# A change to a kernel

A Trainium2 kernel in raw Bass. Each change is traced through the code before it is run; then its result is given, and at the end why.

## The inputs

The reference program's inputs, by name, type and shape:

~~~text
x: float32 [3125, 256]
src: int32 [50000]
dst: int32 [50000]
L0_gnn_W: float32 [256, 256]
L0_gnn_att_src: float32 [8, 32]
L0_gnn_att_dst: float32 [8, 32]
L0_gnn_bias: float32 [256]
L0_gnn_gamma: float32 [256]
L0_gnn_beta: float32 [256]
L0_ffn_router_w: float32 [8, 256]
L0_ffn_w1: float32 [8, 682, 256]
L0_ffn_w2: float32 [8, 256, 682]
L0_ffn_w3: float32 [8, 682, 256]
L1_gnn_W: float32 [256, 256]
L1_gnn_b: float32 [256]
L1_ffn_W_fx: float32 [256, 512]
L1_ffn_b_fx: float32 [512]
L1_ffn_W_x: float32 [256, 512]
L1_ffn_b_x: float32 [512]
L1_ffn_W_slice: float32 [64, 64]
L1_ffn_b_slice: float32 [64]
L1_ffn_W_q: float32 [64, 64]
L1_ffn_W_k: float32 [64, 64]
L1_ffn_W_v: float32 [64, 64]
L1_ffn_W_out: float32 [512, 256]
L1_ffn_b_out: float32 [256]
L1_ffn_temperature: float32 [1, 8, 1, 1]
~~~

## The kernel

This version passes the check below. Parts that the changes do not touch are left out, as marked.

~~~python
from contextlib import ExitStack
import numpy as np
import concourse.bass as bass
from concourse import mybir
F32 = mybir.dt.float32
F32R = mybir.dt.float32r
I32 = mybir.dt.int32
U32 = mybir.dt.uint32
ALU = mybir.AluOpType
ACT = mybir.ActivationFunctionType
AX = mybir.AxisListType.X
N, C, E = 3125, 256, 50000
# ... lines 13 to 15 left out
H, D = 8, 32
EP = 128
ET = 392
SB = 14
NB = ET // SB
Q, J = 98, 4
XW = C + H
RW = C + 2 * H
NO_ROW = ET * EP
NO_CHAIN = ET
BIG = 3e38
EPS = 1e-5
class Steps:
    def __init__(self, sem):
        self.sem, self.n, self.turn = sem, 0, None
    def __call__(self, eng, ins):
        ins.then_inc(self.sem, 1)
        self.n += 1
        eng.wait_ge(self.sem, self.n if self.turn is None else self.turn * self.k + self.n)
    def loop(self, turn, k):
        self.turn, self.k, self.first = turn, k, self.n
    def end(self, turns):
        assert self.n - self.first == self.k, (self.n - self.first, self.k)
        self.n, self.turn = self.first + self.k * turns, None
class Kernel:
    def __init__(self, nc, ctx, out, arrays):
        self.nc, self.ctx, self.out, self.a = nc, ctx, out, arrays
        self.opened = None
        self.steps = {e: Steps(self.sem(f"{e}_steps")) for e in ("pe", "act", "dve", "pool")}
# ... lines 45 to 68 left out
    k.ps = [k.ctx.enter_context(k.nc.psum_tensor(f"bank{i}", [128, 512], F32)) for i in range(8)]
    k.ident = k.sb("ident", [128, 128])
    k.ones = k.sb("ones", [128, 128])
    k.lane = k.sb("lane", [128, EP])
# ... lines 73 to 103 left out
    k.fwd_e = k.sb("fwd_e", [EP, ET], F32, ctx)
    k.bwd_e = k.sb("bwd_e", [EP, ET], F32, ctx)
    k.seat_e = k.sb("seat_e", [EP, ET], F32, ctx)
# ... lines 107 to 113 left out
def first_phase(k):
    nc, st = k.nc, k.steps
    ctx = ExitStack()
    with ctx:
# ... lines 118 to 120 left out
        same = sb("same", [Q, J * EP + 1])
# ... lines 122 to 125 left out
        before = sb("before", [P, NT])
# ... lines 127 to 131 left out
        start, end, last = sb("start", [P, NT]), sb("end", [P, NT]), sb("last", [P, NT])
        last_i, has, t0, t1 = sb("last_i", [P, NT], I32), sb("has", [P, NT]), sb("t0", [P, NT]), sb("t1", [P, NT])
# ... lines 134 to 146 left out
        mark = sb("mark", [1, 1])
# ... lines 148 to 151 left out
        projected, taken, out_done = k.sem("projected"), k.sem("p_taken"), k.sem("p_out_done")
# ... lines 153 to 159 left out
        turned = k.sem("turned")
# ... lines 161 to 171 left out
        def _(sp):
# ... lines 173 to 182 left out
            for i in range(NT // TB):
                sp.wait_ge(taken, (i + 2) * TB)
# ... lines 185 to 197 left out
        def _(act):
# ... lines 199 to 211 left out
            def store(i):
                act.wait_ge(taken, (i + 2) * TB)
                move(act, xh_rows[:, i * TB:(i + 1) * TB, :], k.xh[:, i * TB:(i + 1) * TB, 0:XW], out_done)
            for i in range(NT // TB):
                for s in range(TB):
                    act.wait_ge(xt_turned, i * TB + s + 1 + TB)
                    act.wait_ge(projected, i * TB + s + 1)
                    nc.scalar.copy(xt[:, s, :, :].rearrange("p a n -> p (a n)"), k.ps[s % 3][:, 0:2 * P]).then_inc(xt_made, 1)
# ... lines 220 to 223 left out
        def _(pool):
# ... lines 225 to 238 left out
            nc.gpsimd.memset(bias[:, C:RW], 0.0).then_inc(bias_tail, 1)
# ... lines 240 to 249 left out
            for t in range(NT):
                pool.indirect_dma_start(out=windows[:, t, :], out_offset=None, in_=k.dst_pad.rearrange("(a b) -> a b", b=EP),
                                        in_offset=bass.IndirectOffsetOnAxis(ap=tiles_i[:, t:t + 1], axis=0)).then_inc(windows_in, 16)
        @block.tensor
        def _(pe):
            pe.wait_ge(edges_f, 4)
            pe.wait_ge(consts, 1)
            for b, t in enumerate((dstq, srcq, same, same, seat)):
# ... lines 258 to 260 left out
                last_mm.then_inc(turned, 1)
            pe.wait_ge(ends_b, 1)
            nc.tensor.matmul(k.ps[6][:, 0:ET], k.ident[:, 0:1].to_broadcast([128, 128]), k.dst_e[:, :], start=True, stop=True).then_inc(turned, 1)
            nc.tensor.matmul(k.ps[5][:, 0:ET], k.ident[:, EP - 1:EP].to_broadcast([128, 128]), k.dst_e[:, :], start=True, stop=True).then_inc(turned, 1)
# ... lines 265 to 268 left out
            for i in range(NT // TB):
# ... lines 270 to 276 left out
                for s in range(TB):
                    pe.wait_ge(xt_made, i * TB + s + 1 + TB)
                    pe.wait_ge(taken, i * TB + s + 1)
# ... lines 280 to 283 left out
            nc.tensor.transpose(k.ps[0][0:NT, 0:P], start[:, :], k.ident[0:P, 0:P]).then_inc(starts_turned, 1)
            pe.wait_ge(ends_in, 16)
            nc.tensor.transpose(k.ps[1][0:P, 0:NT], end_t[:, :], k.ident[0:NT, 0:NT]).then_inc(ends_turned, 1)
        @block.vector
        def _(dve):
# ... lines 289 to 301 left out
            v.tensor_scalar(same[:, :], same[:, :], -1.0, BIG, ALU.add, ALU.mult).then_inc(edges_f, 2)
            for b, t in enumerate((k.dst_e, k.src_e, k.fwd_e, k.bwd_e, k.seat_e)):
                dve.wait_ge(turned, b + 1)
# ... lines 305 to 308 left out
            dve.wait_ge(turned, 7)
# ... lines 310 to 320 left out
            dve.sem_inc(taken, TB)
# ... lines 322 to 336 left out
            def take_body(i):
                for s in range(TB):
                    dve.wait_ge(projected, i * TB + s + 1 + TB)
                    v.tensor_tensor(tile_of(k.xh, i * TB + s), k.ps[3 + s][0:P, 0:RW], bias[:, :], ALU.add).then_inc(taken, 1)
# ... lines 341 to 350 left out
            me(dve, v.memset(mark[:, :], 0.0))
# ... lines 352 to 357 left out
            me(dve, v.tensor_tensor(k.deg[:, :], end[:, :], start[:, :], ALU.subtract))
            v.tensor_scalar(has[:, :], k.deg[:, :], 0.0, None, ALU.is_gt)
            me(dve, v.tensor_scalar(last[:, :], end[:, :], -1.0, 0.0, ALU.add, ALU.max))
            me(dve, v.tensor_copy(last_i[:, :], last[:, :]))
            me(dve, v.tensor_single_scalar(tile_i[:, :], last_i[:, :], 7, ALU.logical_shift_right))
            me(dve, v.tensor_copy(tile[:, :], tile_i[:, :]))
            v.tensor_scalar(t0[:, :], last[:, :], -float(NO_ROW), None, ALU.add)
            me(dve, v.scalar_tensor_tensor(out=t1[:, :], in0=tile[:, :], scalar=float(EP), in1=start[:, :],
                                           op0=ALU.mult, op1=ALU.is_gt))
            v.tensor_tensor(t0[:, :], t0[:, :], has[:, :], ALU.mult)
            me(dve, v.tensor_tensor(t1[:, :], t1[:, :], has[:, :], ALU.mult))
            v.tensor_scalar(k.main_row[:, :], t0[:, :], float(NO_ROW), None, ALU.add)
            me(dve, v.tensor_scalar(tile[:, :], tile[:, :], -1.0 - NO_CHAIN, None, ALU.add))
            me(dve, v.tensor_tensor(t1[:, :], t1[:, :], tile[:, :], ALU.mult))
            v.tensor_scalar(k.chain_row[:, :], t1[:, :], float(NO_CHAIN), None, ALU.add)
            me(dve, v.tensor_scalar(t0[:, :], start[:, :], -float(NO_ROW + 1), None, ALU.add))
            me(dve, v.tensor_tensor(t0[:, :], t0[:, :], has[:, :], ALU.mult))
            me(dve, v.tensor_scalar(k.start_row[:, :], t0[:, :], float(NO_ROW + 1), None, ALU.add))
# ... lines 376 to 380 left out
def norm_factors(k, dve, deviations, roots):
    v, me = k.nc.vector, k.steps["dve"]
# ... lines 383 to 385 left out
    v.tensor_tensor(var, even, odd, ALU.subtract)
# ... lines 387 to 396 left out
NE, HID = 8, 682
M = 128
NI = (2 * N + NE * (M - 1)) // M
HB = (0, HID // 4 * 2 + 2, HID)
HW = HB[1]
PG = 10
KB = tuple((HB[a] + 128 * b, min(128, HB[a + 1] - HB[a] - 128 * b)) for a in range(2) for b in range(3))
# ... lines 404 to 408 left out
UNIT_GROUPS = 4
# ... lines 410 to 413 left out
class Turned:
    def __init__(self, k, ctx):
# ... lines 416 to 420 left out
        self.cleared, self.turned, self.kept = (k.gather_sem(f"w_{n}") for n in ("cleared", "turned", "kept"))
    def clear(self):
        self.k.nc.vector.memset(self.stage[2][:, :], 0.0).then_inc(self.cleared, 1)
    def load(self, eng, u, e, m):
        raw, a = self.raw[m], self.k.a[("L0_ffn_w1", "L0_ffn_w3", "L0_ffn_w2")[m]]
        full = 128 * (RB - 1)
        if u > 0:
            eng.wait_ge(self.turned, (3 * u - 2 + m) * UNIT_GROUPS)
# ... lines 429 to 439 left out
    def group(self, m, g):
        raw = self.raw[m]
        if m < 2:
            c, blocks = g // 2, range(4) if g % 2 == 0 else range(4, RB)
            rows, at, first = 128, blocks[0] * 128, c * HID
            ins = [(raw[0:min(128, HID - b * 128), b * C + c * 128:b * C + (c + 1) * 128], b * 128 - at, min(128, HID - b * 128)) for b in blocks]
        else:
            blocks = ((0, 1), (2,), (3, 4), (5,))[g]
            rows, at, first = KB[blocks[0]][1], blocks[0] * C, 0
            ins = [(raw[:, c * HID + KB[b][0]:c * HID + KB[b][0] + rows], (b - blocks[0]) * C + c * 128, 128) for b in blocks for c in range(2)]
        width = ins[-1][1] + ins[-1][2]
        return rows, ins, self.stage[m][0:rows, first + at:first + at + width], width
    def turn(self, pe, u, m, g, banks):
        j = (3 * u + m) * UNIT_GROUPS + g
        rows, ins, out, width = self.group(m, g)
        bank = banks[(m * UNIT_GROUPS + g) % len(banks)]
        if g == 0:
            pe.wait_ge(self.come[m], UNIT_LANDS[m] * u + UNIT_LANDS[m])
        if j >= len(banks):
            pe.wait_ge(self.kept, j - len(banks) + 1)
        for x, at, w in ins:
            t = self.k.nc.tensor.transpose(bank[0:rows, at:at + w], x, self.k.ident[0:x.shape[0], 0:x.shape[0]])
        t.then_inc(self.turned, 1)
    def keep(self, act, u, m, g, banks):
        j = (3 * u + m) * UNIT_GROUPS + g
        rows, ins, out, width = self.group(m, g)
        if g == 0 and u > 0:
            act.wait_ge(self.stored[m], 16 * u)
        act.wait_ge(self.turned, j + 1)
        self.k.nc.scalar.copy(out, banks[(m * UNIT_GROUPS + g) % len(banks)][0:rows, 0:width]).then_inc(self.kept, 1)
def spread_phase(k):
    nc, st = k.nc, k.steps
    ctx = ExitStack()
    with ctx:
# ... lines 474 to 479 left out
        w, banks = k.turned, k.ps[4:8]
        starts_out, sparse_in = k.gather_sem("node_starts_out"), k.sem("sparse_in")
        spread, turned, taken = k.sem("spread"), k.sem("s_turned"), k.sem("s_taken")
# ... lines 483 to 494 left out
        def _(pool):
            for t in range(NT):
                pool.indirect_dma_start(out=k.adst_edge, out_offset=bass.IndirectOffsetOnAxis(ap=k.start_row[:, t:t + 1], axis=0),
                                        in_=k.xh[:, t, XW:RW], in_offset=None, bounds_check=NO_ROW - 1, oob_is_err=False).then_inc(starts_out, 16)
            for j in range(J):
                pool.indirect_dma_start(out=firsts[:, j, :], out_offset=None, in_=k.adst_tab,
                                        in_offset=bass.IndirectOffsetOnAxis(ap=k.tile_dst[:, j:j + 1], axis=0)).then_inc(firsts_in, 16)
            for b in range(HERE):
                for t in range(SB):
                    pool.indirect_dma_start(out=k.slots[b][0][:, t, :], out_offset=None, in_=k.xh_tab,
                                            in_offset=bass.IndirectOffsetOnAxis(ap=k.src_e[:, b * SB + t:b * SB + t + 1], axis=0)).then_inc(k.slots[b][1], 16)
        @block.tensor
        def _(pe):
            for m in range(3):
                for g in range(UNIT_GROUPS):
                    w.turn(pe, 0, m, g, banks)
            pe.wait_ge(spread, H)
            for h in range(H):
                if h >= 4:
                    pe.wait_ge(taken, h - 3)
                for j in range(J):
                    m = nc.tensor.transpose(k.ps[h % 4][:, j * Q:(j + 1) * Q], filled[:, j * EP * H + h:(j + 1) * EP * H:H], k.ident[0:Q, 0:Q])
                m.then_inc(turned, 1)
        @block.scalar
        def _(act):
            act.wait_ge(w.cleared, 1)
            for m in range(3):
                for g in range(UNIT_GROUPS):
                    w.keep(act, 0, m, g, banks)
            for h in range(H):
                act.wait_ge(turned, h + 1)
                nc.scalar.copy(k.adst_e[:, :, h].rearrange("p (q j) -> p j q", j=J), k.ps[h % 4][:, 0:ET].rearrange("p (j q) -> p j q", j=J)).then_inc(taken, 1)
        @block.vector
        def _(dve):
            v = nc.vector
            w.clear()
            st["dve"](dve, v.tensor_tensor(own0[:, :, :], k.xh[:, :, C:C + H], k.xh[:, :, C + H:RW], ALU.add))
            v.scalar_tensor_tensor(out=k.own[:, :, :], in0=own0[:, :, :], scalar=0.2, in1=own0[:, :, :], op0=ALU.mult, op1=ALU.max)
            dve.wait_ge(sparse_in, 16)
            dve.wait_ge(firsts_in, 16 * J)
            st["dve"](dve, v.tensor_copy(sparse[:, :].rearrange("q (j m) -> q j m", j=J)[:, :, 0:H], firsts[:, :, :]))
            for h in range(H):
                v.tensor_tensor_scan(filled[:, h::H], k.cont_q[:, :], sparse[:, h::H], 0.0, ALU.mult, ALU.add).then_inc(spread, 1)
R = 4
HERE = 2
def rows_slots(k, name, width, slots, ctx):
    return [(k.sb(f"{name}_rows{s}", [EP, SB, width], F32, ctx), k.gather_sem(f"{name}_rows_in{s}")) for s in slots]
def edge_phase(k):
    nc, st = k.nc, k.steps
    ctx = ExitStack()
# ... lines 545 to 550 stand in the diff
        sem = lambda n: k.sem(f"gat_{n}")
        same = [sb(f"same{s}", [EP, SB, EP]) for s in range(2)]
        outs = [sb(f"outs{s}", [EP, SB, RW]) for s in range(2)]
        logit0, logit, shifted = (sb(n, [EP, SB, H]) for n in ("logit0", "logit", "shifted"))
        mask8 = sb("mask8", [EP, 2, SB, H])
        masks = sb("masks", [SB * H, 2 * EP])
        maxima = sb("maxima", [SB * H, EP])
        outs_free, lanes, outs_out = sem("outs_free"), sem("lanes"), [sem(f"outs_out{s}") for s in range(2)]
        same_made, mask_made, masks_turned, masks_in = sem("same_made"), sem("mask_made"), sem("masks_turned"), sem("masks_in")
# ... lines 560 to 570 stand in the diff
            sp.sem_inc(outs_free, 2)
            for b in range(NB):
                s = b % 2
                sp.wait_ge(taken, b * SB + SB + BK)
                sp.wait_ge(maxima_in, b + 1)
                sp.dma_start(out_rows[b], outs[s][:, :, :]).then_inc(outs_out[s], 16)
                e, m = b // R, b % R
                if m < 3:
                    w.store(sp, e + 1, e, m)
                    if e < NE - 2:
                        w.load(sp, e + 2, e + 1, m)
                sp.wait_ge(outs_out[s], 16 * (b // 2) + 16)
                sp.sem_inc(outs_free, 1)
            w.all_stored(sp, NE)
        @block.gpsimd
        def _(pool):
            for b in range(HERE, NB):
                if b >= R:
                    pool.wait_ge(sums, b * SB + SB)
                for t in range(SB):
                    pool.indirect_dma_start(out=rows[b % R][:, t, :], out_offset=None, in_=k.xh_tab,
                                            in_offset=bass.IndirectOffsetOnAxis(ap=k.src_e[:, b * SB + t:b * SB + t + 1], axis=0)).then_inc(rows_in[b % R], 16)
        @block.vector
# ... lines 594 to 669 stand in the diff
IB = 7
ITURNS = -(-ITEMS // IB)
ISLOTS = ITURNS * IB
IHALF = ITEMS // 2
GB = 8
GBATCHES = ET // GB
RING = 8
GPAIRS = GB // IP
LAND = 4
class Walk:
    def __init__(self, k, ctx):
        self.k = k
        sb = lambda n, s, d=F32: k.sb(f"walk_{n}", s, d, ctx)
        sem = lambda n: k.sem(f"walk_{n}")
        self.local = sb("local", [128, ISLOTS, IP])
        self.slot, self.node, self.batch = sb("slot", [1, ISLOTS], I32), sb("node", [1, ISLOTS], I32), sb("batch", [1, ISLOTS], I32)
        self.consts, self.lasts, self.reached, self.summed, self.found, self.spread, self.picked, self.laid = (
            sem(n) for n in ("consts", "lasts", "reached", "summed", "found", "spread", "picked", "laid"))
    def scratch(self, ctx):
        sb = lambda n, s, d=F32: self.k.sb(f"walk_{n}", s, d, ctx)
        self.bound, self.pair_row, self.item_row = sb("bound", [NT - 1, 1]), sb("pair_row", [128, PAIRS]), sb("item_row", [128, ISLOTS])
        self.item_col, self.pair_col = sb("item_col", [IHALF, 2]), sb("pair_col", [Q, 2])
        self.past, self.ends, self.trash = sb("past", [NT - 1, PAIRS]), sb("ends", [128, PAIRS]), sb("trash", [IHALF, 2, PAIRS])
        self.at, self.diag = sb("at", [IHALF, 2]), sb("diag", [IHALF, 2, IHALF])
        self.pair, self.tile = sb("pair", [128, ISLOTS]), sb("tile", [128, ISLOTS])
        self.pick, self.pair_i = sb("pick", [Q, 2, ISLOTS]), sb("pair_i", [1, ISLOTS], I32)
    def on_pool(self, pool):
        g = self.k.nc.gpsimd
        iota = lambda out, pattern, base, by: g.iota(out, pattern=pattern, base=base, channel_multiplier=by, allow_small_or_imprecise_dtypes=True)
        iota(self.bound[:, :], [[0, 1]], P, P)
# ... lines 700 to 703 left out
    def on_tensor(self, pe):
        k, t_ = self.k, self.k.nc.tensor
        t_.matmul(k.ps[0][:, 0:ET], k.ident[:, EP - 1:EP].to_broadcast([128, 128]), k.dst_e[:, :], start=True, stop=True).then_inc(self.lasts, 1)
# ... lines 707 to 718 left out
    def on_vector(self, dve):
        k, v, me = self.k, self.k.nc.vector, self.k.steps["dve"]
# ... lines 721 to 729 left out
        for c in range(2):
            m = v.tensor_scalar(self.diag[:, c, :], k.ident[0:IHALF, 0:IHALF], self.at[:, c:c + 1], None, ALU.mult)
# ... lines 732 to 735 left out
        for r in range(2):
            m = v.tensor_scalar(self.pick[:, r, :], self.pair[0:Q, :], self.pair_col[:, r:r + 1], None, ALU.is_equal)
        m.then_inc(self.picked, 1)
        me(dve, v.tensor_tensor(self.tile[:, :], self.item_row[:, :], self.pair[:, :], ALU.subtract))
# ... lines 740 to 750 left out
def sum_phase(k):
    nc, st = k.nc, k.steps
    ctx = ExitStack()
    w = k.walk
    with ctx:
        sb = lambda n, s, d=F32: k.sb(f"sum_{n}", s, d, ctx)
        sem = lambda n: k.sem(f"sum_{n}")
        rows = sb("rows", [EP, RING * GPAIRS, IP, C])
        hot = [sb(f"hot{s}", [EP, IB, IP, P]) for s in range(2)]
        rows_in = [k.gather_sem(f"sum_rows_in{s}") for s in range(RING)]
        landed, hot_made, sums, added, lanes = (sem(n) for n in ("landed", "hot_made", "sums", "added", "lanes"))
        lane = k.ps[IB][:, 0:P]
        block = ctx.enter_context(nc.Block())
        @block.sync
        def _(sp):
            for b in range(GBATCHES):
                sp.wait_ge(rows_in[b % RING], 16 * GB * (b // RING + 1))
                sp.sem_inc(landed, 1)
        @block.gpsimd
        def _(pool):
            for b in range(GBATCHES):
                if b >= RING:
                    pool.wait_ge(sums, GPAIRS * (b - RING) + GPAIRS - 1 + NT)
                for t in range(GB):
                    at = b * GB + t
                    pool.indirect_dma_start(out=rows[:, at // IP % (RING * GPAIRS), at % IP, :], out_offset=None, in_=k.xn_tab,
                                            in_offset=bass.IndirectOffsetOnAxis(ap=k.src_e[:, at:at + 1], axis=0)).then_inc(rows_in[b % RING], 16)
        @block.tensor
        def _(pe):
            for i in range(ITURNS // 2):
                for u in range(2):
                    g = i * 2 + u
                    pe.wait_ge(hot_made, g + 1)
                    for s in range(IB):
                        n = g * IB + s
                        slot = pe.value_load(w.slot[0:1, n:n + 1], min_val=0, max_val=RING * GPAIRS - 1)
                        if s % LAND == 0:
                            last = n + min(LAND, IB - s) - 1
                            pe.wait_ge(landed, pe.value_load(w.batch[0:1, last:last + 1], min_val=1, max_val=GBATCHES))
                        pe.wait_ge(added, n + 1)
                        for c in range(IP):
                            m = nc.tensor.matmul(k.ps[s][0:P, 0:C], hot[u][:, s, c, :], rows[:, bass.ds(slot, 1), c, :].rearrange("p a c -> p (a c)"),
                                                 start=(c == 0), stop=(c == IP - 1))
                        m.then_inc(sums, 1)
        @block.vector
        def _(dve):
            v = nc.vector
            dve.sem_inc(added, IB)
            def mark(g, u):
                v.tensor_tensor(hot[u][:, :, :, :], lane.rearrange("p (a b n) -> p a b n", a=1, b=1).to_broadcast([EP, IB, IP, P]),
                                w.local[:, bass.ds(g * IB, IB), :].rearrange("p i (c n) -> p i c n", n=1).to_broadcast([EP, IB, IP, P]),
                                ALU.is_equal).then_inc(hot_made, 1)
            def add(g, u):
                for s in range(IB):
                    n = g * IB + s
                    node = dve.value_load(w.node[0:1, bass.ds(n, 1)], min_val=0, max_val=NT - 1)
                    dve.wait_ge(sums, n + 1)
                    dve.wait_ge(added, n + IB - 1)
                    into = tile_of(k.sums[(u * IB + s) % 2], node)
                    v.tensor_tensor(into, into, k.ps[s][0:P, 0:C], ALU.add).then_inc(added, 1)
            v.tensor_copy(lane, k.lane[:, 0:P]).then_inc(lanes, 1)
            dve.wait_ge(lanes, 1)
            mark(0, 0)
            for i in range(ITURNS // 2 - 1):
                mark(i * 2 + 1, 1)
                add(i * 2, 0)
                mark(i * 2 + 2, 0)
                add(i * 2 + 1, 1)
            mark(ITURNS - 1, 1)
            add(ITURNS - 2, 0)
            add(ITURNS - 1, 1)
def gather_rows(pool, into, table, row, rows_in):
    for t in range(NT):
        pool.indirect_dma_start(out=into[:, t, :], out_offset=None, in_=table,
                                in_offset=bass.IndirectOffsetOnAxis(ap=row[:, t:t + 1], axis=0)).then_inc(rows_in, 16)
def join_phase(k):
    nc, st = k.nc, k.steps
    ctx = ExitStack()
    BODIES = NT // TB
    w = RW
    with ctx:
# ... lines 832 to 836 left out
        den_t, max_t, den_c, max_c, neg, keep, scale = (sb(n, [H, ET]) for n in ("den_t", "max_t", "den_c", "max_c", "neg", "keep", "scale"))
        xh = sb("xh", [P, NT, C])
        mains, chains = sb("main", [128, NT, RW]), sb("chain", [128, NT, RW])
# ... lines 840 to 846 left out
        lasts_in, turned, drops, factors, spread, scanned, back, rows_made, stored = (
            sem(n) for n in ("lasts_in", "turned", "drops", "factors", "spread", "scanned", "back", "rows_made", "stored"))
# ... lines 849 to 855 left out
        def _(sp):
            sp.dma_start(lasts[:, :, :], k.parts[0:ET * EP, :].rearrange("(q j e) c -> q j e c", q=Q, j=J)[:, :, EP - 1, 0:w]).then_inc(lasts_in, 16)
            for i, name in enumerate(("L0_gnn_gamma", "L0_gnn_beta")):
# ... lines 859 to 867 left out
        def _(pe):
            pe.wait_ge(lasts_in, 16)
            for c in range(2):
                for j in range(J):
                    m = nc.tensor.transpose(k.ps[2 + c][0:H, j * Q:(j + 1) * Q], lasts[:, j, C + c * H:C + (c + 1) * H], k.ident[0:Q, 0:Q])
                m.then_inc(turned, 1)
            for c in range(2):
                for j in range(J):
                    m = nc.tensor.transpose(k.ps[c][:, j * Q:(j + 1) * Q], lasts[:, j, c * 128:(c + 1) * 128], k.ident[0:Q, 0:Q])
                m.then_inc(turned, 1)
# ... lines 878 to 897 left out
        def _(act):
            move(act, xh[:, :, :], k.xh_tab.rearrange("(t p) c -> p t c", p=P)[:, :, 0:C], xh_in)
            act.wait_ge(drops, 1)
            nc.scalar.activation(keep[:, :], keep[:, :], ACT.Exp).then_inc(factors, 1)
            nc.scalar.activation(scale[:, :], scale[:, :], ACT.Exp).then_inc(factors, 1)
            act.wait_ge(vecs_in, 32)
            act.wait_ge(scanned, 3)
            nc.scalar.copy(beta, rowv[:, 1, :]).then_inc(beta_kept, 1)
            act.wait_ge(gaps, 1)
            nc.scalar.activation(early, gap[:, :, :, :], ACT.Exp).then_inc(weights, 1)
            act.wait_ge(gaps, 2)
            nc.scalar.activation(wt[:, :, :, :], gap[:, :, :, :], ACT.Exp).then_inc(weights, 1)
# ... lines 910 to 915 left out
        def _(dve):
# ... lines 917 to 924 left out
            dve.wait_ge(turned, 2)
# ... lines 926 to 930 left out
            v.tensor_tensor(scale[:, :], max_t[:, :], max_c[:, :], ALU.subtract).then_inc(drops, 1)
            lay(den_t, 2, H)
            for c in range(2):
                dve.wait_ge(turned, c + 3)
                lay(last_t[c], c, 128)
            dve.wait_ge(factors, 2)
            v.tensor_tensor(keep[:, :], keep[:, :], k.joins[0:H, :], ALU.mult).then_inc(factors, 1)
            me(dve, v.tensor_tensor(den_t[:, :], den_t[:, :], scale[:, :], ALU.mult))
            v.tensor_tensor_scan(den_c[:, :], keep[:, :], den_t[:, :], 0.0, ALU.mult, ALU.add).then_inc(scanned, 1)
# ... lines 940 to 954 left out
            v.tensor_tensor(gap[:, 1, :, :], k.own[:, :, :], top1[:, :, :], ALU.subtract).then_inc(gaps, 1)
# ... lines 956 to 970 left out
            v.tensor_tensor(gap[:, 1, :, :], m2, top[:, :, :], ALU.subtract).then_inc(gaps, 1)
# ... lines 972 to 986 left out
            for i in range(BODIES):
                feat = main[:, i * TB:(i + 1) * TB, 0:C]
                v.tensor_tensor(feat, feat, over(mean[:, :]), ALU.subtract).then_inc(centred, 1)
# ... lines 990 to 1000 left out
class Turning:
    def __init__(self, k, name, ctx):
# ... lines 1003 to 1005 left out
        self.made, self.turned, self.kept, self.multiplied, self.taken = (
            k.sem(f"{name}_{n}") for n in ("made", "turned", "kept", "multiplied", "taken"))
    def on_tensor(self, pe, multiply):
        pe.sem_inc(self.turned, TB)
        pe.sem_inc(self.multiplied, TB)
        for i in range(NT // TB):
            for s in range(TB):
# ... lines 1013 to 1016 left out
                m.then_inc(self.turned, 1)
            for s in range(TB):
                pe.wait_ge(self.kept, i * TB + s + 1 + TB)
                pe.wait_ge(self.taken, i * TB + s + 1)
                multiply(i, s).then_inc(self.multiplied, 1)
    def on_scalar(self, act):
        act.sem_inc(self.kept, TB)
        for i in range(NT // TB):
            for s in range(TB):
                act.wait_ge(self.turned, i * TB + s + 1 + TB)
                act.wait_ge(self.multiplied, i * TB + s + 1)
                self.k.nc.scalar.copy(self.xt[:, s, :, :].rearrange("p a n -> p (a n)"), self.k.ps[s % 3][:, 0:2 * P]).then_inc(self.kept, 1)
    def on_vector(self, dve, fill, take=None, after=None, take_all=None):
        bodies = NT // TB
        def fill_body(i):
            for s in range(TB):
                dve.wait_ge(self.turned, i * TB + s + 1)
                fill(i * TB + s, s).then_inc(self.made, 1)
        def take_body(i):
            if take_all is not None:
                dve.wait_ge(self.multiplied, i * TB + 2 * TB)
                take_all(i).then_inc(self.taken, TB)
                return
            for s in range(TB):
                dve.wait_ge(self.multiplied, i * TB + s + 1 + TB)
                take(i * TB + s, s).then_inc(self.taken, 1)
            if after is not None:
                dve.wait_ge(self.taken, i * TB + 2 * TB)
                for s in range(TB):
                    after(i * TB + s)
        dve.sem_inc(self.taken, TB)
# ... lines 1048 to 1055 left out
def router_phase(k):
    nc, st = k.nc, k.steps
    ctx = ExitStack()
    with ctx:
# ... lines 1060 to 1067 left out
        both, tot, inc, slot = (sb(n, [P, NT, NE]) for n in ("both", "tot", "inc", "slot"))
        expert, item, lane = sb("expert", [P, NE]), sb("item", [P, NI]), sb("lane", [P, M])
# ... lines 1070 to 1073 left out
        before = sb("before", [P, P])
# ... lines 1075 to 1081 left out
        of_item, turn = sb("of_item", [1, NI]), sb("turn", [1, NI])
        full, rank, sums = sb("full", [1, NE]), sb("rank", [1, NE]), sb("sums", [1, 2, NE])
# ... lines 1084 to 1130 left out
        def _(act):
# ... lines 1132 to 1134 left out
            nc.scalar.activation(prob[:, :, :], prob[:, :, :], ACT.Exp).then_inc(exped, 1)
        @block.vector
        def _(dve):
# ... lines 1138 to 1154 left out
            v.tensor_tensor(prob[:, :, :], prob[:, :, :], wide(peak), ALU.subtract).then_inc(less_peak, 1)
# ... lines 1156 to 1199 left out
            lanes, items, columns = (a.rearrange("p j t -> p (j t)") for a in (lo[:, :, :], hi[:, :, :], column[:, :, :]))
# ... lines 1201 to 1241 left out
def split(k, pool, r):
# ... lines 1243 to 1245 left out
    k.nc.gpsimd.tensor_tensor(low, raw, high, ALU.subtract).then_inc(k.w_split, 1)
def experts_phase(k):
# ... lines 1248 to 1250 left out
    with ctx:
# ... lines 1252 to 1268 left out
        HH = [HB[a + 1] - HB[a] for a in range(2)]
# ... lines 1270 to 1272 left out
        def _(sp):
            for r in range(1, NE):
                sp.wait_ge(k.w_split, r)
                e = sp.value_load(k.load_expert[0:1, r:r + 1], min_val=0, max_val=NE - 1)
                sp.dma_start(k.staged[:, :], k.w_tab[bass.ds(e, 1), :, :].rearrange("a p w -> (a p) w")).then_inc(k.staged_in, 16)
# ... lines 1278 to 1281 left out
        def _(pool):
            for i in range(NI):
                if i >= X:
                    pool.wait_ge(x_in[i % X], 16 * (i // X))
                pool.indirect_dma_start(out=x[:, i, :], out_offset=None, in_=k.xn_tab,
                                        in_offset=bass.IndirectOffsetOnAxis(ap=k.slot_token[:, i:i + 1], axis=0)).then_inc(x_in[i % X], 16)
# ... lines 1288 to 1292 left out
        def steps(start, item, finish):
# ... lines 1294 to 1298 left out
        def _(pe):
# ... lines 1300 to 1311 left out
            def go_up(i, s, a, slot):
                pe.wait_ge(x_kept, i + 2)
                pe.wait_ge(h_made, 2 * i + a + 1)
                for m, bank in enumerate((UP[a], GATE[a])):
                    n = 0
                    for c in range(2):
                        for px, pw in PRODUCTS:
                            last = nc.tensor.matmul(bank[:, 0:HH[a]], xt[s][px][:, c, :], part(slot, up_at(m, pw, c) + HB[a], 128, HH[a]),
                                                    start=(n == 0), stop=(n == 5))
                            n += 1
                last.then_inc(up, 1)
            def turn_h(n, a):
                pe.wait_ge(h_made, n + 3)
                pe.wait_ge(h_kept, n + 1)
                for b in range(3):
                    rows = KB[3 * a + b][1]
                    m = nc.tensor.transpose(TH[0:rows, b * M:(b + 1) * M], h[a][:, b * 128:b * 128 + rows], k.ident[:, :])
                m.then_inc(h_turned, 1)
            def go_down(i, s, a, slot):
# ... lines 1331 to 1334 left out
                for b in range(3):
                    rows = KB[3 * a + b][1]
# ... lines 1337 to 1369 left out
        def _(act):
            act.sem_inc(y_kept, 2)
            rows = k.y_tab.rearrange("(i p) c -> i p c", p=M)
            def keep_x(i, s):
                act.wait_ge(x_turned, i + 1)
                act.wait_ge(up, 2 * i)
                nc.scalar.copy(xt[s][0][:, :, :].rearrange("p a m -> p (a m)"), TURN[:, 0:2 * M]).then_inc(x_high, 1)
# ... lines 1377 to 1380 left out
            def keep_h(n, a):
# ... lines 1382 to 1384 left out
                nc.scalar.copy(ht[a][0][0:TAIL[a], 2, :], TH[0:TAIL[a], 2 * M:3 * M]).then_inc(h_high, 1)
            def keep_y(i, s):
# ... lines 1387 to 1389 left out
                nc.scalar.copy(y[s][:, :], DOWN[s][:, 0:C]).then_inc(y_kept, 1)
                act.wait_ge(y_kept, i + 3)
                act.dma_start(rows[i], y[s][:, :]).then_inc(y_out[s], 16)
# ... lines 1393 to 1514 left out
HD = 64
# ... lines 1516 to 1616 left out
def attention_phase(k):
    nc, st = k.nc, k.steps
    ctx = ExitStack()
    with ctx:
# ... lines 1621 to 1626 left out
        logit = sb("logit", [P, TB, H, HD])
# ... lines 1628 to 1636 left out
        made, turned, kept, logits, biased, peaked, less, exped, summed, weighed, w_turned, w_kept, added = (
# ... lines 1638 to 1648 left out
        def _(sp):
            rows = k.out.rearrange("(t p) c -> p t c", p=P)
# ... lines 1651 to 1655 left out
        def _(pool):
# ... lines 1657 to 1663 left out
            def weigh(t, s):
                pool.wait_ge(summed, t + 1)
                g.tensor_tensor(logit[:, s, :, :], logit[:, s, :, :], total[:, s, :].rearrange("p (h a) -> p h a", a=1).to_broadcast([P, H, HD]), ALU.mult).then_inc(weighed, 1)
# ... lines 1667 to 1674 left out
        def _(pe):
            t_ = nc.tensor
            pe.wait_ge(xones, 2)
            def turn(t, s):
                pe.wait_ge(made, t + 1)
                pe.wait_ge(kept, t + 1)
                for c in range(2):
                    m = t_.transpose(T[:, c * P:(c + 1) * P], xn[:, s, c * 128:(c + 1) * 128], k.ident[0:P, 0:P])
                m.then_inc(turned, 1)
# ... lines 1684 to 1758 left out
        def _(act):
# ... lines 1760 to 1763 left out
            def keep(t, s):
                act.wait_ge(turned, t + 1)
                a_.copy(xt[:, s, :, :].rearrange("p a n -> p (a n)"), T[:, 0:2 * P]).then_inc(kept, 1)
# ... lines 1767 to 1789 left out
        def _(dve):
# ... lines 1791 to 1841 left out
            for d in range(2):
                rows = slice(64 * d, 64 * d + 64)
# ... lines 1844 to 1850 left out
            for d in range(2):
                rows = slice(64 * d, 64 * d + 64)
# ... lines 1853 to 1875 left out
                k.adst_e = k.sb("adst_e", [EP, ET, H], F32, gat)
# ... lines 1877 to 1925 left out
~~~

## The check

Each version is built for the chip and then run in the instruction-level simulator with its race detector on. The run must end, and the outputs must be finite and agree with the reference within bounds. A version can fail by a data race, a semaphore race, a deadlock, NaN or inf, wrong values, a read of memory that it has not written, or a refusal by the build. The simulator fills memory that was never written with NaN and refuses most reads of bytes that still belong to an earlier tile. The race detector takes semaphore waits and drains, with what follows from them, as order. Queue order serves between TensorE's matmuls and transposes, except in the row-tile case below; on another engine it does not order a compute instruction's write after an earlier compute instruction's read, whatever the distance. It also counts as data races, when nothing orders them, two engines on one PSUM bank and 32-partition quadrant, reads included; two matmuls from different row tiles of one tiling mode into one bank and quadrant; and two Pool instructions in which different Q7 cores both read or both write the same 16 partitions, the cores being counted from each operand's start partition. A wait on an engine's compute instruction covers its earlier compute instructions. Most reads of SBUF or PSUM bytes last written under another tensor's name are refused, padding included.

## Change 1, to the kernel above

~~~diff
--- before.py
+++ after.py
@@ -545,6 +545,7 @@
     sums_w = C + H
     BK = 4
     UNITS_AT = (2, 5, 8, 11)
+    TURN_AT = 10
     rows, rows_in = zip(*k.slots)
     with ctx:
         sb = lambda n, s, d=F32: k.sb(f"gat_{n}", s, d, ctx)
@@ -560,11 +561,12 @@
         logits_made, logits_turned = sem("logits_made"), sem("logits_turned")
         maxima_made, maxima_turned, maxima_in, less_max = sem("maxima_made"), sem("maxima_turned"), sem("maxima_in"), sem("less_max")
         weights_made, messages, sums, taken = sem("weights_made"), sem("messages"), sem("sums"), sem("taken")
-        w, banks = k.turned, k.ps[5:8]
+        w, banks = k.turned, k.ps[5:7]
         block = ctx.enter_context(nc.Block())
-        turned_logit, turned_mask = k.ps[0][0:SB * H, 0:EP], k.ps[0][0:SB * H, 0:2 * EP]
-        running, weight = k.ps[0][0:SB * H, EP:2 * EP], k.ps[0][:, EP:EP + SB * H]
-        turned_max, lane = k.ps[0][:, 2 * EP:2 * EP + SB * H], k.ps[0][:, 3 * EP:4 * EP]
+        steps = (k.ps[0], k.ps[7])
+        turned_mask, turned_logit, running = ([bank[0:SB * H, a:a + n] for bank in steps] for a, n in ((0, 2 * EP), (0, EP), (EP, EP)))
+        weight, turned_max = ([bank[:, a:a + SB * H] for bank in steps] for a in (EP, 2 * EP))
+        lane = k.ps[0][:, 3 * EP:4 * EP]
         @block.sync
         def _(sp):
             out_rows = k.parts[0:ET * EP, :].rearrange("(b t e) c -> b e t c", t=SB, e=EP)
@@ -594,76 +596,104 @@
         def _(dve):
             v, me = nc.vector, st["dve"]
             me(dve, v.tensor_copy(lane, k.lane[:, :]))
-            for i in range(NB // R):
-                for s in range(R):
-                    b = i * R + s
-                    dve.wait_ge(sums, b * SB + SB * (R - 1))
-                    v.tensor_tensor(same[s % 2][:, :, :], lane.rearrange("p (t e) -> p t e", t=1).to_broadcast([EP, SB, EP]),
-                                    k.seat_e[:, bass.ds(b * SB, SB)].rearrange("p (t a) -> p t a", a=1).to_broadcast([EP, SB, EP]),
-                                    ALU.is_equal).then_inc(same_made, 1)
-                    for m, mask in enumerate((k.fwd_e, k.bwd_e)):
-                        last = v.tensor_scalar(mask8[:, m, :, :], mask[:, bass.ds(b * SB, SB)].rearrange("p (t a) -> p t a", a=1).to_broadcast([EP, SB, H]),
-                                               1.0, None, ALU.mult)
-                    last.then_inc(mask_made, 1)
-                    dve.wait_ge(rows_in[s], 16 * SB * i + 16 * SB)
-                    me(dve, v.tensor_tensor(logit0[:, :, :], rows[s][:, :, C:C + H], k.adst_e[:, bass.ds(b * SB, SB), :], ALU.add))
-                    v.scalar_tensor_tensor(out=logit[:, :, :], in0=logit0[:, :, :], scalar=0.2, in1=logit0[:, :, :], op0=ALU.mult, op1=ALU.max).then_inc(logits_made, 1)
-                    dve.wait_ge(logits_turned, b + 1)
-                    v.tensor_tensor_scan(running, masks[:, 0:EP], turned_logit, -BIG, ALU.add, ALU.max).then_inc(lanes, 1)
-                    dve.wait_ge(lanes, b + 1)
-                    v.tensor_tensor_scan(maxima[:, ::-1], masks[:, EP:2 * EP][:, ::-1], running[:, ::-1], -BIG, ALU.add, ALU.max).then_inc(maxima_made, 1)
-                    dve.wait_ge(maxima_in, b + 1)
-                    v.tensor_tensor(shifted[:, :, :], logit[:, :, :], turned_max.rearrange("p (t h) -> p t h", h=H), ALU.subtract).then_inc(less_max, 1)
-                    dve.wait_ge(weights_made, b + 2)
-                    for half in range(2):
-                        t0, t1 = half * SB // 2, (half + 1) * SB // 2
-                        f = rows[s][:, t0:t1, 0:C].rearrange("p t (h d) -> p t h d", h=H)
-                        v.tensor_tensor(f, f, weight[:, t0 * H:t1 * H].rearrange("p (t h a) -> p t h a", h=H, a=1).to_broadcast([EP, SB // 2, H, D]),
-                                        ALU.mult).then_inc(messages, 1)
+            def mark(b):
+                dve.wait_ge(sums, b * SB + SB * (R - 1))
+                v.tensor_tensor(same[b % 2][:, :, :], lane.rearrange("p (t e) -> p t e", t=1).to_broadcast([EP, SB, EP]),
+                                k.seat_e[:, b * SB:(b + 1) * SB].rearrange("p (t a) -> p t a", a=1).to_broadcast([EP, SB, EP]),
+                                ALU.is_equal).then_inc(same_made, 1)
+                for m, mask in enumerate((k.fwd_e, k.bwd_e)):
+                    last = v.tensor_scalar(mask8[:, m, :, :], mask[:, b * SB:(b + 1) * SB].rearrange("p (t a) -> p t a", a=1).to_broadcast([EP, SB, H]),
+                                           1.0, None, ALU.mult)
+                last.then_inc(mask_made, 1)
+            def sum_logits(b):
+                dve.wait_ge(rows_in[b % R], 16 * SB * (b // R) + 16 * SB)
+                me(dve, v.tensor_tensor(logit0[:, :, :], rows[b % R][:, :, C:C + H], k.adst_e[:, b * SB:(b + 1) * SB, :], ALU.add))
+                v.scalar_tensor_tensor(out=logit[:, :, :], in0=logit0[:, :, :], scalar=0.2, in1=logit0[:, :, :], op0=ALU.mult, op1=ALU.max).then_inc(logits_made, 1)
+            def find_maxima(b):
+                dve.wait_ge(logits_turned, b + 1)
+                v.tensor_tensor_scan(running[b % 2], masks[:, 0:EP], turned_logit[b % 2], -BIG, ALU.add, ALU.max).then_inc(lanes, 1)
+                dve.wait_ge(lanes, b + 1)
+                v.tensor_tensor_scan(maxima[:, ::-1], masks[:, EP:2 * EP][:, ::-1], running[b % 2][:, ::-1], -BIG, ALU.add, ALU.max).then_inc(maxima_made, 1)
+                dve.wait_ge(maxima_in, b + 1)
+                v.tensor_tensor(shifted[:, :, :], logit[:, :, :], turned_max[b % 2].rearrange("p (t h) -> p t h", h=H), ALU.subtract).then_inc(less_max, 1)
+            def weigh(b):
+                dve.wait_ge(weights_made, b + 2)
+                for half in range(2):
+                    t0, t1 = half * SB // 2, (half + 1) * SB // 2
+                    f = rows[b % R][:, t0:t1, 0:C].rearrange("p t (h d) -> p t h d", h=H)
+                    v.tensor_tensor(f, f, weight[b % 2][:, t0 * H:t1 * H].rearrange("p (t h a) -> p t h a", h=H, a=1).to_broadcast([EP, SB // 2, H, D]),
+                                    ALU.mult).then_inc(messages, 1)
+            mark(0)
+            sum_logits(0)
+            for b in range(NB):
+                find_maxima(b)
+                if b < NB - 1:
+                    mark(b + 1)
+                weigh(b)
+                if b < NB - 1:
+                    sum_logits(b + 1)
         @block.tensor
         def _(pe):
             pe.sem_inc(sums, R * SB)
-            for i in range(NB // R):
-                for s in range(R):
-                    b = i * R + s
-                    pe.wait_ge(mask_made, b + 1)
-                    for m in range(2):
-                        mm = nc.tensor.transpose(turned_mask[:, EP * m:EP * (m + 1)], mask8[:, m, :, :].rearrange("p t h -> p (t h)"), k.ident[:, :])
-                    mm.then_inc(masks_turned, 1)
-                    pe.wait_ge(masks_in, b + 1)
-                    pe.wait_ge(logits_made, b + 1)
-                    nc.tensor.transpose(turned_logit, logit[:, :, :].rearrange("p t h -> p (t h)"), k.ident[:, :]).then_inc(logits_turned, 1)
-                    pe.wait_ge(maxima_made, b + 1)
-                    nc.tensor.transpose(turned_max, maxima[:, :], k.ident[0:SB * H, 0:SB * H]).then_inc(maxima_turned, 1)
-                    pe.wait_ge(same_made, b + 1)
-                    for t in range(SB):
-                        if t % (SB // 2) == 0:
-                            pe.wait_ge(messages, 2 * b + 1 + 2 * t // SB)
-                        pe.wait_ge(taken, b * SB + t + 1)
-                        nc.tensor.matmul(k.ps[1 + (s * SB + t) % BK][:, 0:sums_w], same[s % 2][:, t, :], rows[s][:, t, 0:sums_w],
-                                         start=True, stop=True).then_inc(sums, 1)
-                        if s < 3 and t in UNITS_AT:
-                            w.turn(pe, i + 1, s, UNITS_AT.index(t), banks)
+            def turn_masks(b):
+                pe.wait_ge(mask_made, b + 1)
+                for m in range(2):
+                    mm = nc.tensor.transpose(turned_mask[b % 2][:, EP * m:EP * (m + 1)], mask8[:, m, :, :].rearrange("p t h -> p (t h)"), k.ident[:, :])
+                mm.then_inc(masks_turned, 1)
+            def turn_logits(b):
+                pe.wait_ge(masks_in, b + 1)
+                pe.wait_ge(logits_made, b + 1)
+                nc.tensor.transpose(turned_logit[b % 2], logit[:, :, :].rearrange("p t h -> p (t h)"), k.ident[:, :]).then_inc(logits_turned, 1)
+            def turn_maxima(b):
+                pe.wait_ge(maxima_made, b + 1)
+                nc.tensor.transpose(turned_max[b % 2], maxima[:, :], k.ident[0:SB * H, 0:SB * H]).then_inc(maxima_turned, 1)
+            def add_edges(b, t):
+                n = b * SB + t
+                pe.wait_ge(taken, n + 1)
+                nc.tensor.matmul(k.ps[1 + n % BK][:, 0:sums_w], same[b % 2][:, t, :], rows[b % R][:, t, 0:sums_w],
+                                 start=True, stop=True).then_inc(sums, 1)
+                if b % R < 3 and t in UNITS_AT:
+                    w.turn(pe, b // R + 1, b % R, UNITS_AT.index(t), banks)
+            turn_masks(0)
+            turn_logits(0)
+            turn_maxima(0)
+            for b in range(NB):
+                pe.wait_ge(same_made, b + 1)
+                for half in range(2):
+                    pe.wait_ge(messages, 2 * b + 1 + half)
+                    for t in range(half * SB // 2, (half + 1) * SB // 2):
+                        add_edges(b, t)
+                        if t == TURN_AT and b < NB - 1:
+                            turn_logits(b + 1)
+                    if half == 0 and b < NB - 1:
+                        turn_masks(b + 1)
+                if b < NB - 1:
+                    turn_maxima(b + 1)
         @block.scalar
         def _(act):
             act.sem_inc(taken, BK)
             act.sem_inc(weights_made, 1)
-            for i in range(NB // R):
-                for s in range(R):
-                    b = i * R + s
-                    act.wait_ge(masks_turned, b + 1)
-                    nc.scalar.copy(masks[:, :], turned_mask).then_inc(masks_in, 1)
-                    act.wait_ge(outs_free, b + 1)
-                    act.wait_ge(maxima_turned, b + 1)
-                    nc.scalar.copy(outs[s % 2][:, :, C + H:RW], turned_max.rearrange("p (t h) -> p t h", h=H)).then_inc(maxima_in, 1)
-                    act.wait_ge(less_max, b + 1)
-                    nc.scalar.activation(rows[s][:, :, C:C + H], shifted[:, :, :], ACT.Exp)
-                    nc.scalar.activation(weight, shifted[:, :, :].rearrange("p t h -> p (t h)"), ACT.Exp).then_inc(weights_made, 1)
-                    for t in range(SB):
-                        act.wait_ge(sums, b * SB + t + 1 + R * SB)
-                        nc.scalar.copy(outs[s % 2][:, t, 0:sums_w], k.ps[1 + (s * SB + t) % BK][:, 0:sums_w]).then_inc(taken, 1)
-                        if s < 3 and t in UNITS_AT:
-                            w.keep(act, i + 1, s, UNITS_AT.index(t), banks)
+            def keep_masks(b):
+                act.wait_ge(masks_turned, b + 1)
+                nc.scalar.copy(masks[:, :], turned_mask[b % 2]).then_inc(masks_in, 1)
+            def exps(b):
+                act.wait_ge(outs_free, b + 1)
+                act.wait_ge(maxima_turned, b + 1)
+                nc.scalar.copy(outs[b % 2][:, :, C + H:RW], turned_max[b % 2].rearrange("p (t h) -> p t h", h=H)).then_inc(maxima_in, 1)
+                act.wait_ge(less_max, b + 1)
+                nc.scalar.activation(rows[b % R][:, :, C:C + H], shifted[:, :, :], ACT.Exp)
+                nc.scalar.activation(weight[b % 2], shifted[:, :, :].rearrange("p t h -> p (t h)"), ACT.Exp).then_inc(weights_made, 1)
+            keep_masks(0)
+            for b in range(NB):
+                exps(b)
+                for t in range(SB):
+                    n = b * SB + t
+                    act.wait_ge(sums, n + 1 + R * SB)
+                    nc.scalar.copy(outs[b % 2][:, t, 0:sums_w], k.ps[1 + n % BK][:, 0:sums_w]).then_inc(taken, 1)
+                    if b % R < 3 and t in UNITS_AT:
+                        w.keep(act, b // R + 1, b % R, UNITS_AT.index(t), banks)
+                    if t == SB // 2 and b < NB - 1:
+                        keep_masks(b + 1)
 IP = 2
 PAIRS = ET // IP
 ITEMS = PAIRS + NT - 1
~~~

### Trace

1. The diff, hunk by hunk.
 - Constants: `TURN_AT = 10` is added.
 - Banks: `banks` goes from `k.ps[5:8]` to `k.ps[5:7]`. The step scratch becomes a pair over `(k.ps[0], k.ps[7])`: `turned_mask`, `turned_logit`, `running`, `weight`, `turned_max`. `lane` stays `k.ps[0][:, 3 * EP:4 * EP]`.
 - Vector: the body becomes `mark`, `sum_logits`, `find_maxima`, `weigh`. `mark(b + 1)` now sits between `find_maxima(b)` and `weigh(b)`, and `sum_logits(b + 1)` follows `weigh(b)`.
 - Tensor: `turn_masks(b+1)` comes after half 0 and `turn_logits(b+1)` after t = 10. `turn_maxima(b+1)` comes after t = 13.
 - Scalar: `keep_masks(b+1)` comes after the copy at t = 7, and `exps(b)` comes before the copies.

2. Layout. A bank is 512 fp32. The columns are turned_mask 0..255, turned_logit 0..127, running 128..255, weight 128..239, turned_max 256..367 and lane 384..511 (bank 0 only). Everything fits. The edge sums use banks 1 to 4 and the unit transposes use 5 and 6, so bank 7 is free for steps. PSUM operands are fp32. Each Vector instruction takes at most one tensor from PSUM: the scan reads `masks` in SBUF and `turned_logit` in PSUM, and the subtraction reads `logit` in SBUF. No new operand form is illegal.

3. Do two unit banks still match their waits? `turn` picks `(m * UNIT_GROUPS + g) % 2` and waits `kept >= j - 1`. The first in this phase is j = 12, on bank 5, with kept already 12 from the spread phase. j = 14 returns to bank 5 and waits for kept 13, which means item 12 was copied. Since 12 groups per expert is even, alternation continues across experts. `keep` uses the same index. This closes.

4. Can the pipeline hang? Take NB = 28.
 - Trip 0: PE runs `turn_masks(0)` after mask_made 1, `turn_logits(0)` after masks_in 1 and logits_made 1, then `turn_maxima(0)` after maxima_made 1. ACT copies the maxima (outs_free is 2) and DVE writes `shifted`. ACT then raises weights_made to 2. DVE runs `mark(1)`, with `sums >= 56` already met by `pe.sem_inc(sums, R * SB)` = 56, then `weigh(0)`.
 - PE does t = 0..6, then `turn_masks(1)` (mask_made 2 precedes `weigh(0)` on DVE), then t = 7..10. `turn_logits(1)` needs masks_in 2, issued by ACT after its t = 7 copy. It also needs logits_made 2, which follows `weigh(0)`. Both arrive.
 - Middle, b = 13: `mark(14)` wants 14*14+42 = 238, an actual count of 182 = 13*14, so batches 0..12 are done and `same[0]` is free. PE does not need `mark(14)` for that.
 - The last trip, b = 27, skips every b+1 part.
 - Pool at b = 4 waits for sums 70, an actual 14, which is batch 0 finished. No cycle appears.

5. SBUF reuse.
 - `mask8` is rewritten by `mark(b+1)` after `find_maxima(b)` has waited `logits_turned >= b+1`, which covers the earlier mask transposes on PE.
 - `logit` is rewritten after `weigh(b)` waited `weights_made >= b+2`. ACT issues that increment after `less_max >= b+1`, so the subtraction's read is finished.
 - `masks` is rewritten by `keep_masks(b+1)` after ACT waited `less_max >= b+1`, covering both scans.
 - `maxima` is rewritten after `turn_maxima(b)`, known through maxima_in.
 All closed.

6. Banks shared between steps, PE against the others. `turn_masks(b+1)` writes the other bank. At b = 1 it writes bank 0 while DVE in `weigh(1)` reads weight in bank 7. It waits mask_made 3, which covers the lane read of `mark(2)`, and the last reads of weight in bank 0 were in `weigh(0)`, covered by messages. `turn_logits(2)` waits masks_in, so ACT's read of bank 0 is over. These are ordered.

7. Does the lane read of `mark(b+1)` meet an ACT access of bank 0? `mark` reads `lane.rearrange(...)`, bank 0, all 128 partitions. ACT in `exps(b)` runs `nc.scalar.activation(weight[b % 2], ...)`, which for even b is bank 0, columns 128..239, all 128 partitions. For b = 0, DVE issues the subtraction with `less_max` 1, then goes to `mark(1)`. Its only wait is `dve.wait_ge(sums, 56)`, already met by the initial 56. ACT waits `less_max >= 1`, writes the exponentials into rows, then writes weight in bank 0.
 DVE does not wait on weights_made until `weigh(0)`, after the lane read. ACT waits on nothing that `mark(1)` raises: `same_made` and `mask_made` are waited on only by PE, and ACT's next wait touching them comes after the weight write. So neither order is enforced.

8. Does disjointness of columns save it? The Trainium skill's page on PSUM says ScalarE and VectorE touching one bank and 32-partition quadrant at the same time collide even at disjoint columns, with reads counted. The check states the same rule. All four quadrants overlap here, so the pair in step 7 is a conflict.

9. Other trips. For odd b, ACT's weight write goes to bank 7 while `mark(b+1)` reads bank 0, which is clean. For b = 2, `mark(3)` waits sums 84, an actual 28, meaning batches 0 and 1 are done; that again says nothing of ACT's weight write for batch 2. The conflict recurs on every even b up to 26. In the earlier order, `mark(b)` followed `weigh(b-1)`, whose weights_made wait had ordered ACT's write ahead of the lane read; that wait now comes after the read.

10. Weighing. Deadlock, unit banks, buffer reuse and operand legality closed. The remaining fault is the unordered pair in bank 0: DVE's lane read in `mark(1)` against ACT's write of `weight[0]`. It occurs in the first trip, independent of data, and no wait separates the two. The forecast is a data race, reported as a PSUM bank conflict.

Verdict before the run: it fails with a data race (chance of passing: 4 in 100).

### Result

The version failed with a data race.

~~~text
PsumBankConflict: PSUM bank conflict (core 0): Activation WRITE(bank0) and the earlier DVE READ(bank0) both use PSUM bank 0, partitions 0-31, and nothing orders them: the earlier instruction is DVE instruction #227 and engine Activation is only synchronized with DVE instructions through #226.
Prior Instruction I-2631 : DVE TensorTensor wait:S[gat_sums]>=56 out=[dt.float32@gat_same1_set:[[1792, 128], [1, 1792]]] in=[dt.float32@bank0_set+384:[[512, 128], [0, 14], [1, 128]], dt.float32@seat_e_set+14:[[392, 128], [1, 14], [0, 128]]] op=AluOpType.is_equal  update:S[gat_same_made]++1
Current Instruction I-4555 : ACT Activation out=[dt.float32@bank0_set+128:[[512, 128], [1, 112]]] in=[dt.float32@gat_shifted_set:[[112, 128], [1, 112]], 0, 1, 0] func=ActivationFunctionType.Exp  update:S[gat_weights_made]++1
~~~

## Trying a fix

Step 7 found this. DVE #227, I-2631, is `mark(1)` reading `lane` (`bank0_set+384`); I-4555 is ACT's `weight[0]` write (`bank0_set+128`), synchronized only through #226. Each mark needs its lane in its own batch's step bank, opposite ACT's weight bank, keeping the early mark.

~~~diff
--- before.py
+++ after.py
@@ -567,5 +567,5 @@
         turned_mask, turned_logit, running = ([bank[0:SB * H, a:a + n] for bank in steps] for a, n in ((0, 2 * EP), (0, EP), (EP, EP)))
         weight, turned_max = ([bank[:, a:a + SB * H] for bank in steps] for a in (EP, 2 * EP))
-        lane = k.ps[0][:, 3 * EP:4 * EP]
+        lane = [bank[:, 3 * EP:4 * EP] for bank in steps]
         @block.sync
         def _(sp):
@@ -596,8 +596,9 @@
         def _(dve):
             v, me = nc.vector, st["dve"]
-            me(dve, v.tensor_copy(lane, k.lane[:, :]))
+            for copied in lane:
+                me(dve, v.tensor_copy(copied, k.lane[:, :]))
             def mark(b):
                 dve.wait_ge(sums, b * SB + SB * (R - 1))
-                v.tensor_tensor(same[b % 2][:, :, :], lane.rearrange("p (t e) -> p t e", t=1).to_broadcast([EP, SB, EP]),
+                v.tensor_tensor(same[b % 2][:, :, :], lane[b % 2].rearrange("p (t e) -> p t e", t=1).to_broadcast([EP, SB, EP]),
                                 k.seat_e[:, b * SB:(b + 1) * SB].rearrange("p (t a) -> p t a", a=1).to_broadcast([EP, SB, EP]),
                                 ALU.is_equal).then_inc(same_made, 1)
~~~

`mark(b + 1)` now reads the step bank that ACT's `weight[b % 2]` write leaves alone. ACT's earlier write there was awaited by `weigh(b - 1)`, and `turn_masks(b + 1)` waits for `mask_made` after the read. Columns 384 to 511 of bank 7 are free, and unit transposes keep to banks 5 and 6. The extra copy adds one awaited DVE step. The remaining risk is another unordered pair hidden by the first message. Chance of passing: 88 in 100.

The patched version passed the check.

The run confirms that alternating `lane` between the two step banks clears the reported pair and that no second fault shows under the check; the patched version was not run on a chip. The patch cures the fault without a new wait between engines. `mark(b + 1)` stays ahead of `weigh(b)`, so no overlap is given up. The price is one more awaited copy at the start and columns 384 to 511 of bank 7.

## Why change 1 failed

The deciding rule, stated by the check and by the Trainium skill's PSUM page, goes by bank and quadrant, not by address. Before change 1, `mark(b)` came after the previous batch's `weights_made` wait, and the PE and ACT accesses of bank 0 for batch b followed it through `mask_made` and `masks_turned`, so the lane read was ordered on both sides.

A chip is exposed too: that page measured VectorE reads against ScalarE writes raising `PSUM_COLLISION`, with colliding reads mostly returning wrong data. Whether the two overlap in time here was not run.

The trace in hindsight. The forecast was right, by the right cause. Steps 7 and 8 decided it, and they hold. Recounted: `mark(1)` waits 14 + 42 = 56, `mark(3)` waits 84, an actual 28, and the last even batch with a following mark is 26. Step 3's unit wait, `kept >= j - 1`, is correct for two banks, and the patched version keeps those two banks. The failing run settles the bank conflict only. The hang check of step 4 and the buffer checks of step 5 are supported indirectly, by the patched version, which passed with the same order of steps after its one extra copy at the start.

To carry over. When a software pipeline moves an instruction ahead of a wait, list every PSUM bank it reads or writes, banks that hold constants included, and find what orders it against the other engines' accesses of that bank and quadrant, whatever the columns.
